# A change to a kernel

A Trainium2 kernel in raw Bass. Each change is traced through the code before it is run; then its result is given, and at the end why.

## The inputs

From the reference program:

~~~python
kernel_name = 'mk_decoder_postln_d2_seqx_r8_21abf2'
~~~

The reference program's inputs, by name, type and shape:

~~~text
x: float32 [2, 512, 128]
ctx_768: float32 [2, 77, 96]
mask_1x1xSxS2_bk0: bool [1, 1, 512, 77]
L0_attn_ln_g: float32 [128]
L0_attn_ln_b: float32 [128]
L0_attn_Wq: float32 [128, 128]
L0_attn_bq: float32 [128]
L0_attn_Wk: float32 [128, 128]
L0_attn_bk: float32 [128]
L0_attn_Wv: float32 [128, 128]
L0_attn_bv: float32 [128]
L0_attn_Wo: float32 [128, 128]
L0_attn_bo: float32 [128]
L0_xattn_ln_gamma: float32 [128]
L0_xattn_ln_beta: float32 [128]
L0_xattn_Wq: float32 [128, 1024]
L0_xattn_Wkv: float32 [96, 2048]
L0_xattn_Wo: float32 [1024, 128]
L0_xattn_bo: float32 [128]
L0_ffn_shared_w1: float32 [512, 128]
L0_ffn_shared_b1: float32 [512]
L0_ffn_shared_w2: float32 [128, 512]
L0_ffn_shared_b2: float32 [128]
L0_ffn_router_w: float32 [8, 128]
L0_ffn_router_b: float32 [8]
L0_ffn_spec_w1: float32 [8, 512, 128]
L0_ffn_spec_b1: float32 [8, 512]
L0_ffn_spec_w2: float32 [8, 128, 512]
L0_ffn_spec_b2: float32 [8, 128]
L1_attn_ln_w: float32 [128]
L1_attn_ln_b: float32 [128]
L1_attn_Wq: float32 [128, 128]
L1_attn_Wk: float32 [128, 128]
L1_attn_Wv: float32 [128, 256]
L1_attn_Wb: float32 [128, 4]
L1_attn_o_norm_w: float32 [64]
L1_attn_Wo: float32 [256, 128]
L1_xattn_Wq: float32 [128, 128]
L1_xattn_bq: float32 [128]
L1_xattn_Wk: float32 [96, 128]
L1_xattn_bk: float32 [128]
L1_xattn_Wv: float32 [96, 128]
L1_xattn_bv: float32 [128]
L1_xattn_Wo: float32 [128, 128]
L1_xattn_bo: float32 [128]
L1_xattn_ln_gamma: float32 [128]
L1_xattn_ln_beta: float32 [128]
L1_ffn_gate_w: float32 [8, 128]
L1_ffn_expert_gate: float32 [8, 352, 128]
L1_ffn_expert_up: float32 [8, 352, 128]
L1_ffn_expert_down: float32 [8, 128, 352]
L1_ffn_shared_gate: float32 [352, 128]
L1_ffn_shared_up: float32 [352, 128]
L1_ffn_shared_down: float32 [128, 352]
~~~

## The kernel

This version passes the check below. Parts that the changes do not touch are left out, as marked.

~~~python
import numpy as np
import concourse.bass as bass
from concourse import mybir
from contextlib import ExitStack
FP = mybir.dt.float32
U32 = mybir.dt.uint32
I32 = mybir.dt.int32
U8 = mybir.dt.uint8
F16 = mybir.dt.float16
ALU = mybir.AluOpType
ACT = mybir.ActivationFunctionType
AX = mybir.AxisListType
P = 128
B, S, D = 2, 512, 128
HT = S // P
NT = B * HT
CTX, CD = 77, 96
XH, XD = 16, 64
XI = XH * XD
E = 8
NE = E + 1
F0 = 512
# ... lines 23 to 25 left out
GH, GK, GV = 4, 32, 64
CH = 32
NC = S // CH
NM = HT * GH
EH = 16
EP = EH * CTX
EK = (EP + P - 1) // P
ARENA = 17600
XS, WS, HS = 2.0 ** 10, 2.0 ** 6, 2.0 ** 4
PASSES = ((0, 0), (0, 1), (1, 0))
WG = 3
MAGIC = float(0x5F3759DF)
COLS = ["a_g", "a_b", "a_bq", "a_bk", "a_bv", "x_g", "x_b", "d_g", "d_b", "e_bq", "d_on"]
ROWS = [("a_bo", 128), ("x_bo", 128), ("f_b2", 128), ("e_bq", 128), ("e_bk", 128), ("e_bv", 128),
        ("e_bo", 128), ("e_g", 128), ("e_b", 128), ("f_rb", 8)]
ROFF = {}
# ... lines 42 to 45 left out
RTOT = _o
TABS = [("ident", 128), ("head8", 128), ("low_incl", 32),
        ("blk_neg", 128), ("head4", GH), ("ehead", EH), ("iota", 8), ("vmask", EK * 144)]
TOFF = {}
# ... lines 50 to 53 left out
TTOT = _o
def program(nc, a):
    ctx = ExitStack()
    with ctx:
        def sb(name, shape, dt=FP):
            return ctx.enter_context(nc.sbuf_tensor(name, shape, dt))
        def sem(name):
            return ctx.enter_context(nc.semaphore(name))
        ps = ctx.enter_context(nc.psum_tensor("ps", [P, 8, 512], FP))
# ... lines 63 to 65 left out
        spread = sb("spread", [CTX, EK * P])
# ... lines 67 to 82 left out
        we = sb("we", [P, 2, 128])
        wekv = sb("wekv", [CD, 256])
        def tab(n):
            return tabs[:, TOFF[n][0]:TOFF[n][0] + TOFF[n][1]]
        def row(n):
            return rows[:, ROFF[n][0]:ROFF[n][0] + ROFF[n][1]]
        def col(n):
            return cols[:, COLS.index(n):COLS.index(n) + 1]
        ident = tab("ident")
        z = sb("z", [P, NT, D])
        xT = sb("xT", [P, B * S])
# ... lines 94 to 106 left out
            def __init__(self):
                self.at = 0
            def __call__(self, *dims):
                n = int(np.prod(dims))
                v = arena[:, self.at:self.at + n]
                self.at += n
                assert self.at <= ARENA, self.at
                names = " ".join(f"d{i}" for i in range(len(dims)))
                if len(dims) > 1:
                    v = v.rearrange(f"p ({names}) -> p {names}", **{f"d{i}": d for i, d in enumerate(dims) if i})
                return v
# ... lines 118 to 140 left out
            "p (b t h w) -> p b t h w", b=2, t=HT, h=GH)
        d_sq = d_u
        inv_a = sb("inv_a", [P, CH * CH])
        inv_x = sb("inv_x", [P, CH * CH])
        inv_t = sb("inv_t", [P, 256])
        mbd = w1f[:, 0:2 * NM * 128].rearrange("p (m j) -> p m j", j=128)
        ybd = w2f[:, 0:2 * NM * 128].rearrange("p (m j) -> p m j", j=128)
        d_T = wx[:, 0:3072].rearrange("p (b w n) -> p b w n", b=2, w=3)
        d_wT = wx[:, 3072:4096].rearrange("p (b n) -> p b n", b=2)
        e_kv = z[0:CTX, :, :].rearrange("p t d -> p (t d)")[:, 0:B * 272].rearrange(
            "p (b n) -> p b n", b=B)
        e_k1 = xT[:, 0:B * CTX].rearrange("p (b k) -> p b k", b=B)
        flat = hid[:, :, :, :].rearrange("p a c n -> p (a c n)")
        e_sq = flat[0:CTX, 0:B * 128].rearrange("p (b n) -> p b n", b=B)
        e_kT = flat[:, 0:B * EP].rearrange("p (b n) -> p b n", b=B)
        e_p = w1f[:, 0:2 * EP].rearrange("p (a n) -> p a n", a=2)
        e_q = w1f[:, B * EP:B * EP + 1024].rearrange("p (b n) -> p b n", b=B)
        e_o = w1f[:, B * EP + 1024:B * EP + 1280].rearrange("p (b n) -> p b n", b=2)
        e_oT = w1f[:, B * EP + 1280:B * EP + 1536].rearrange("p (b n) -> p b n", b=2)
        e_vb = w2f[:, 0:B * EK * 144].rearrange("p (b k n) -> p b k n", b=B, k=EK)
        e_pT = [v.rearrange("p (k n) -> p k n", k=EK)
                for v in (w2f[:, B * EK * 144:B * EK * 144 + EK * 128],
                          arena[:, ARENA - EK * 128:ARENA])]
        VG = [(b, k, min(k + 3, EK)) for b in range(B) for k in range(0, EK, 3)]
        FD = NE * 2 * F1
        FW = FD + NE * 3 * D
        f_gu = arena[:, 0:FD].bitcast(F16).rearrange("p (s e f) -> p s e f", s=2, e=NE)
        f_dn = arena[:, FD:FW].bitcast(F16).rearrange("p (s e f) -> p s e f", s=2, e=NE)
        assert FW + 3 * WG * 2 * F1 <= ARENA - EK * 128
        xs, hp = [], []
        for at0 in (0, FW):
            n = at0 + B * S
            xs.append(arena[:, at0:n].bitcast(F16).rearrange("p (b s n) -> p b s n", b=B, s=2))
            hp.append(arena[:, n:n + 4096 if not at0 else n + 3072].bitcast(F16).rearrange(
                "p (a s c n) -> p a s c n", a=2, s=2, n=512))
        SPLITS = []
        for name, dst, w in (("w1", w1, F0), ("w2", w2, F0), ("f_gu", f_gu, 2 * F1), ("f_dn", f_dn, 3 * D)):
            for k in range(0, NE, WG):
                n = len(SPLITS)
                if name in ("w1", "w2"):
                    stage = hid[:, n % 2, :, :].rearrange("p c n -> p (c n)")[:, 0:WG * w]
                else:
                    o = FW + (n - 6) % 3 * WG * 2 * F1
                    stage = arena[:, o:o + WG * w]
# ... lines 185 to 187 left out
        def s(name):
            if name not in sems:
                sems[name] = sem(name)
            return sems[name]
        LOADS = [("x", res[:, :, :], a["x"].rearrange("(t p) d -> p t d", p=P)),
                 ("tabs", tabs[:, :], a["tabs"]),
# ... lines 194 to 205 left out
                 ("wdo", wdo[:, :, :], a["wdo"]),
                 ("we", we[:, :, :], a["we"]),
                 ("wekv", wekv[:, :], a["wekv"]),
                 ("spread", spread[:, :], a["spread"])]
        def need(eng, *names):
            for n in names:
                eng.wait_ge(s("in_" + n), 16)
        A, X, F, G, EX, H = range(6)
        def turn_bank(use, half):
            return 4 * half + 3 if use == EX else 6 + half
        def nth(use, half):
            return 2 * use + half + 1
        def tok(half):
            return slice(half * S, half * S + S)
        def til(half):
            return slice(half * HT, half * HT + HT)
        NI = NT + 3
        RING = []
        for i in range(NI):
# ... lines 225 to 230 left out
        RAT = {e: n for n, e in enumerate(RING)}
        def ring(n):
            return 3 + n % 3
        def ringed(kind, i, r):
            return 1 + sum(e[0] != "y" for e in RING[:RAT[(kind, i, r)]])
        def ring_free(eng, n):
            if n >= 3:
                kind, i, r = RING[n - 3]
                if kind == "y":
                    eng.wait_ge(s("b_yadd"), i + 1)
                else:
                    eng.wait_ge(s("b_ringed"), ringed(kind, i, r))
        rs = [sm[:, 48:64], sm[:, 448:464], sm[:, 464:480]]
        def r_l(half):
            return sm[:, 64 + 32 * half:96 + 32 * half].rearrange("p (t e) -> p t e", e=E)
        def r_e(half):
            return sm[:, 160 + 32 * half:192 + 32 * half].rearrange("p (t e) -> p t e", e=E)
        block = ctx.enter_context(nc.Block())
        @block.sync
        def _(sp):
            for name, dst, src in LOADS:
                sp.dma_start(dst, src).then_inc(s("in_" + name), 16)
            for n, (src, stage, _) in enumerate(SPLITS):
                if n in (2, 3, 4, 5, 9, 10, 11):
                    sp.wait_ge(s("w_split"), n - 1 if n < 6 else n - 2)
                if n == 6:
                    sp.wait_ge(s("z_ready"), nth(EX, 1))
                sp.dma_start(stage, src).then_inc(s("in_split%d" % n), 16)
            for half in range(2):
                sp.wait_ge(s("out_ready"), half + 1)
                sp.dma_start(a["out"].rearrange("(t p) d -> p t d", p=P)[:, til(half), :],
                             res[:, til(half), :]).then_inc(s("stored"), 16)
            sp.wait_ge(s("stored"), 32)
        @block.gpsimd
        def _(pool):
# ... lines 266 to 269 left out
            def split_up(stage, high, low, done):
                scale = wscale[:, 0:1].unsqueeze(1).to_broadcast(list(stage.shape))
                nc.gpsimd.tensor_tensor(high, stage, scale, ALU.mult)
                highs[0] += 1
                nc.gpsimd.tensor_tensor(stage, stage, scale, ALU.mult).then_inc(s("w_high"), 1)
                pool.wait_ge(s("w_high"), highs[0])
                nc.gpsimd.tensor_tensor(low, stage, high, ALU.subtract).then_inc(s(done), 1)
            def split(n):
                _, stage, dst = SPLITS[n]
                pool.wait_ge(s("in_split%d" % n), 16)
                split_up(stage, dst[:, 0], dst[:, 1], "w_split")
# ... lines 281 to 284 left out
            def weigh(t):
                pool.wait_ge(s("b_rs"), t + 1)
                sc = b_s[:, t % 3, :].rearrange("p (h k) -> p h k", k=CTX)
                nc.gpsimd.tensor_tensor(sc, sc, rs[t % 3].unsqueeze(2).to_broadcast([P, XH, CTX]),
                                        ALU.mult).then_inc(s("b_prob"), 1)
# ... lines 290 to 347 left out
            for n, (b, k0, k1) in enumerate(VG):
                pool.wait_ge(s("e_spread"), n + 1)
                nc.gpsimd.tensor_tensor(e_vb[:, b, k0:k1, :], e_vb[:, b, k0:k1, :], vm[:, k0:k1, :],
                                        ALU.mult).then_inc(s("e_vb"), 1)
            for n in range(6, 12):
                split(n)
# ... lines 354 to 360 left out
        def _(act):
            def turn(use, half, g=None, b=None):
                act.wait_ge(s("turned"), nth(use, half))
                kw = dict(scale=col(g), bias=col(b)) if g else {}
                nc.scalar.activation(xT[:, tok(half)], ps[:, turn_bank(use, half), :], ACT.Identity, **kw).then_inc(
                    s("xT_ready"), 1)
            need(act, "cols")
# ... lines 368 to 393 left out
            def b_exp(t):
                act.wait_ge(s("b_sub"), t + 1)
                nc.scalar.activation(b_s[:, t % 3, :], b_s[:, t % 3, :], ACT.Exp).then_inc(s("b_exp"), 1)
            turn(X, 0, "x_g", "x_b")
            for i in range(NI):
# ... lines 399 to 407 left out
                if 2 <= i < NT + 2:
                    for r in range(4):
                        n = RAT[("pT", i - 2, r)]
                        act.wait_ge(s("b_ring"), n + 1)
                        nc.scalar.activation(
                            b_pT[0:CTX, 4 * r:4 * r + 4, :],
                            ps[0:CTX, ring(n), :].rearrange("p (j n) -> p j n", j=4),
                            ACT.Copy).then_inc(s("b_ringed"), 1)
                if i < NT and i != HT - 1:
                    b_exp(i)
                if 2 <= i < NT + 2:
# ... lines 419 to 422 left out
                    nc.scalar.activation(b_oT[:, t % 2, 0], ps[:, 6:8, :].rearrange("p b (c n) -> p (b c) n", n=128),
                                         ACT.Copy, scale=HS).then_inc(s("b_high"), 1)
            def split_x(which, half):
                use = (F, H)[which]
                turn(use, half)
                act.wait_ge(s("xT_ready"), nth(use, half))
                if which:
                    act.wait_ge(s("w_split"), 12)
                nc.scalar.activation(xs[which][:, half, 0, :], xT[:, tok(half)], ACT.Copy, scale=XS).then_inc(
                    s("x_high"), 1)
            def r_exp(which, half):
                act.wait_ge(s("r_shift"), 2 * which + half + 1)
                nc.scalar.activation(r_e(half), r_e(half), ACT.Exp).then_inc(s("r_exp"), 1)
# ... lines 436 to 481 left out
            nc.scalar.activation(e_kv[:, :, 0:256], ps[0:CTX, 3, :].rearrange("p (b n) -> p b n", b=B),
                                 ACT.Copy).then_inc(s("e_kv"), 1)
            for half in range(2):
                for w in range(3):
                    act.wait_ge(s("d_turn_ps"), 3 * half + w + 1)
                    nc.scalar.activation(d_T[:, half, w, :], ps[:, 4 * half + w, :], ACT.Copy).then_inc(
                        s("d_turn"), 1)
            act.wait_ge(s("d_ab"), 1)
            nc.scalar.activation(d_P.rearrange("p (b t) i -> p b t i", b=8),
                                 ps[:, :, 0:256].rearrange("p b (t w i) -> p b t w i", t=HT, w=2)[:, :, :, 1, :],
                                 ACT.Copy).then_inc(s("d_pt"), 1)
            act.wait_ge(s("e_kT_ps"), 1)
            nc.scalar.activation(e_k1, ps[:, 0, 0:B * CTX].rearrange("p (b k) -> p b k", b=B),
                                 ACT.Copy).then_inc(s("e_k1"), 1)
            for half in range(2):
                act.wait_ge(s("d_uw_ps"), half + 1)
                uw = ps[:, 4 * half:4 * half + 4, 0:384].rearrange("p t (h w) -> p t h w", h=GH)
                for t in range(HT):
                    nc.scalar.activation(d_u[:, half, t, :, :], uw[:, t, :, 0:GV], ACT.Copy)
                    ins = nc.scalar.activation(d_w[:, half, t, :].rearrange("p (h k) -> p h k", h=GH),
                                               uw[:, t, :, GV:96], ACT.Copy)
                ins.then_inc(s("d_uw"), 1)
            for n, half in enumerate((1, 0)):
                act.wait_ge(s("d_wT_ps"), n + 1)
                nc.scalar.activation(d_wT[:, half, :], ps[:, 4 * half, :], ACT.Copy).then_inc(s("d_wT"), 1)
            for t in range(HT):
                act.wait_ge(s("d_o_ps"), t + 1)
                o = ps[:, 6 + t % 2, :].rearrange("p (b n) -> p b n", b=2)
                nc.scalar.activation(d_o[:, :, t, :, :].rearrange("p b h w -> p b (h w)"), o, ACT.Copy)
                nc.scalar.activation(d_sq[:, :, t, :, :].rearrange("p b h w -> p b (h w)"), o,
                                     ACT.Square).then_inc(s("d_sq"), 1)
            for n, (b, k0, k1) in enumerate(VG):
                act.wait_ge(s("e_vb_ps"), n + 1)
                nc.scalar.activation(e_vb[:, b, k0:k1, :],
                                     ps[:, 4 + n % 2, 0:144 * (k1 - k0)].rearrange("p (k n) -> p k n", n=144),
                                     ACT.Copy).then_inc(s("e_spread"), 1)
            for half in range(2):
                for w in range(2):
                    act.wait_ge(s("d_oT_ps"), 2 * half + w + 1)
                    nc.scalar.activation(d_T[:, half, w, :], ps[:, 4 * half + w, :], ACT.Copy).then_inc(
                        s("d_oT"), 1)
            act.wait_ge(s("e_kT"), 2)
            for half in range(2):
                turn(EX, half)
                act.wait_ge(s("e_q_ps"), half + 1)
                nc.scalar.activation(e_q[:, half, :], ps[:, 2 * half, :], ACT.Identity,
                                     bias=col("e_bq")).then_inc(s("e_q"), 1)
            for i in range(NT + 3):
                if i < NT:
                    act.wait_ge(s("e_sc"), i + 1)
                    act.wait_ge(s("e_scale"), i // HT + 1)
                    nc.scalar.activation(e_p[:, i % 2, :].rearrange("p (i k) -> p i k", i=4),
                                         ps[:, 0:4, 0:4 * CTX], ACT.Exp,
                                         scale=sm[:, 256 + i:257 + i]).then_inc(s("e_exp"), 1)
                if 3 <= i:
                    t = i - 3
                    act.wait_ge(s("e_oT_ps"), t + 1)
                    nc.scalar.activation(e_oT[:, t % 2, :], ps[:, 6 + t % 2, 256:384], ACT.Copy).then_inc(
                        s("e_oT"), 1)
                if 1 <= i <= NT:
                    t = i - 1
                    if t >= 2:
                        act.wait_ge(s("e_pv"), t - 1)
                    for r in range(3):
                        n = 3 * t + r
                        act.wait_ge(s("e_pT_ps"), n + 1)
                        if r < 2:
                            ins = nc.scalar.activation(e_pT[t % 2][:, 4 * r:4 * r + 4, :],
                                                       ps[:, 4 + n % 2, :].rearrange("p (k n) -> p k n", k=4),
                                                       ACT.Copy)
                        else:
                            nc.scalar.activation(e_pT[t % 2][:, 8, :], ps[:, 4 + n % 2, 0:128], ACT.Copy)
                            ins = nc.scalar.activation(e_pT[t % 2][0:EP - 9 * 128, 9, :],
                                                       ps[0:EP - 9 * 128, 4 + n % 2, 128:256], ACT.Copy)
                        ins.then_inc(s("e_pT"), 1)
            split_x(1, 0)
            r_exp(1, 0)
            def f_high(n):
                g, c = divmod(n, 3)
                w = F1C[c][1]
                act.wait_ge(s("f_h"), n + 1)
                if g >= 2:
                    act.wait_ge(s("f_y"), g - 1)
                nc.scalar.activation(hp[1][0:w, g % 2, 0, c, :], hid[0:w, g % 2, c, :], ACT.Copy).then_inc(
                    s("f_high"), 1)
            for n in range(6 * NE):
# ... lines 568 to 581 left out
        def _(dve):
            done = [0]
            def link(ins):
                done[0] += 1
                ins.then_inc(s("dve_chain"), 1)
                dve.wait_ge(s("dve_chain"), done[0])
            def bc(ap, shape):
                return ap.to_broadcast(shape)
            def inv_sqrt(v, y, w, last=False):
                link(nc.vector.tensor_scalar(w.bitcast(U32), v.bitcast(U32), 1, None,
                                             ALU.logical_shift_right))
                link(nc.vector.tensor_scalar(y.bitcast(I32), w.bitcast(I32), -1.0, MAGIC, ALU.mult, ALU.add))
                for n in range(3):
                    link(nc.vector.tensor_tensor(w, y, y, ALU.mult))
                    link(nc.vector.scalar_tensor_tensor(w, w, -0.5, v, ALU.mult, ALU.mult))
                    ins = nc.vector.scalar_tensor_tensor(y, w, 1.5, y, ALU.add, ALU.mult)
                    if last and n == 2:
                        return ins
                    link(ins)
            def norm(src, dst, half):
                link(norm_sums(src, half))
                return norm_apply(src, dst, half)
            def norm_sums(src, half):
                for t in range(HT * half, HT * half + HT):
                    ins = nc.vector.bn_stats(bn6[:, t, :], src[:, t, :])
                link(ins)
                for t in range(HT * half, HT * half + HT):
                    ins = nc.vector.bn_aggr(bn2[:, t, :], bn6[:, t, :])
                link(ins)
                v, w, y = rt[:, 0, 0:HT], rt[:, 1, 0:HT], rt[:, 2, 0:HT]
                link(nc.vector.tensor_scalar(v, bn2[:, til(half), 1], 1e-5, None, ALU.add))
                return inv_sqrt(v, y, w, last=True)
            def norm_apply(src, dst, half):
                y = rt[:, 2, 0:HT]
                for t in range(HT):
                    ins = nc.vector.tensor_scalar(dst[:, HT * half + t, :], src[:, HT * half + t, :],
                                                  bn2[:, HT * half + t, 0:1], y[:, t:t + 1],
                                                  ALU.subtract, ALU.mult)
                return ins
            def rowb(n, k):
                return row(n).unsqueeze(1).to_broadcast([P, k, ROFF[n][1]])
            def shift(which, half, extra):
                L, Ex = r_l(half), r_e(half)
                dve.wait_ge(s("r_logit"), 2 * which + half + 1)
                lp = ps[:, 6 + half, 0:HT * E].rearrange("p (t e) -> p t e", e=E)
                if extra is None:
                    link(nc.vector.tensor_copy(L, lp))
                else:
                    link(nc.vector.tensor_tensor(L, lp, rowb(extra, HT), ALU.add))
                m = sm[:, 300:304]
                link(nc.vector.tensor_reduce(m, L, AX.X, ALU.max))
                nc.vector.tensor_tensor(Ex, L, m.unsqueeze(2).to_broadcast([P, HT, E]),
                                        ALU.subtract).then_inc(s("r_shift"), 1)
            def route(which, half, eps):
# ... lines 636 to 658 left out
                for k in range(2):
                    link(nc.vector.tensor_tensor(hit[k], iota,
                                                 at[:, :, k:k + 1].to_broadcast([P, HT, E]), ALU.is_equal))
                    link(nc.vector.tensor_tensor(hit[k], hit[k],
                                                 top[:, :, k:k + 1].to_broadcast([P, HT, E]), ALU.mult))
                nc.vector.tensor_tensor(comb[:, til(half), :], hit[0], hit[1], ALU.add).then_inc(
                    s("r_comb"), 1)
                dve.wait_ge(s("r_comb"), 2 * which + half + 1)
# ... lines 667 to 678 left out
            for half in range(2):
                nc.vector.tensor_tensor(a_prod[:, tok(half)], a_qkv[:, 0, tok(half)], a_kd, ALU.mult).then_inc(
                    s("a_prod"), 1)
            nc.vector.tensor_tensor(a_vd, a_qkv[:, 2, tok(0)], a_qkv[:, 2, tok(1)], ALU.subtract)
# ... lines 683 to 689 left out
            def join(half, bank, name, n):
                dve.wait_ge(s(name), n)
                link(nc.vector.tensor_tensor(pre[:, til(half), :],
                                             ps[:, bank, :].rearrange("p (t d) -> p t d", t=HT),
                                             pre[:, til(half), :], ALU.add))
# ... lines 695 to 701 left out
            def low_x(which, half):
                dve.wait_ge(s("x_high"), 2 * which + half + 1)
                nc.vector.scalar_tensor_tensor(xs[which][:, half, 1, :], xT[:, tok(half)], XS,
                                               xs[which][:, half, 0, :], ALU.mult, ALU.subtract).then_inc(
                    s("x_low"), 1)
            def to_experts(half):
                norm_apply(pre, res, half).then_inc(s("z_ready"), 1)
                dve.wait_ge(s("z_ready"), nth(F, half))
                link(nc.vector.tensor_tensor(pre[:, til(half), :], res[:, til(half), :],
                                             rowb("f_b2", HT), ALU.add))
# ... lines 712 to 753 left out
            def gather(which, half, e, bank):
                for t in range(HT * half, HT * half + HT):
                    y = ps[:, bank, 128 * (t % HT):128 * (t % HT) + 128]
                    if e == 0:
                        ins = nc.vector.scalar_tensor_tensor(pre[:, t, :], y, 1.0 / (WS * HS), pre[:, t, :],
                                                             ALU.mult, ALU.add)
                    else:
                        ins = nc.vector.scalar_tensor_tensor(pre[:, t, :], y, comb[:, t, e - 1:e],
                                                             pre[:, t, :], ALU.mult, ALU.add)
                return ins
            def c_low(g):
                for c in range(C0):
                    dve.wait_ge(s("c_high"), C0 * g + c + 1)
                    nc.vector.scalar_tensor_tensor(hp[0][:, g % 2, 1, c, :], hid[:, g % 2, c, :], HS,
                                                   hp[0][:, g % 2, 0, c, :], ALU.mult,
                                                   ALU.subtract).then_inc(s("c_low"), 1)
            route(0, 0, 0.0)
            def twice(half):
                nc.vector.tensor_tensor(pre[:, til(half), :], res[:, til(half), :], res[:, til(half), :],
                                        ALU.add)
# ... lines 774 to 824 left out
            link(nc.vector.memset(e_kv[:, :, 256:272], 1.0))
            dve.wait_ge(s("e_kv"), 1)
            o = ROFF["e_bk"][0]
            link(nc.vector.tensor_tensor(e_kv[:, :, 0:256], e_kv[:, :, 0:256],
# ... lines 829 to 846 left out
            def at(buf, off, *dims):
                row_len = int(np.prod(buf.shape[1:]))
                return bass.AP(tensor=buf[:, :].tensor, offset=off,
                               ap=[[row_len, P]] + [list(d) for d in dims])
# ... lines 851 to 868 left out
                        def piece(v, n):
                            buf, o, si, sk, sj, sg = v
                            if g > ni:
                                return at(buf, o + si * n, (sg, g), (sk, nk), (sj, nj))
                            return at(buf, o + sg * n, (si, ni), (sk, nk), (sj, nj))
# ... lines 874 to 894 left out
            def d_square_sums(t):
                dve.wait_ge(s("d_sq"), t + 1)
                return nc.vector.tensor_reduce(vv.rearrange("p (b t h) -> p b t h", b=2, t=HT)[:, :, t, :],
                                               d_sq[:, :, t, :, :], AX.X, ALU.add)
            def d_less_ws(t):
                dve.wait_ge(s("d_ws"), t + 1)
                u = d_u[:, :, t, :, :].rearrange("p b h w -> p b (h w)")
                nc.vector.tensor_tensor(u, u, ps[:, 4 + t % 2, :].rearrange("p (b n) -> p b n", b=2),
                                        ALU.subtract).then_inc(s("d_u"), 1)
# ... lines 904 to 918 left out
            for half in range(2):
                o = d_o[:, half, :, :, :].rearrange("p t h w -> p (t h) w")
                nc.vector.tensor_tensor(
                    o, o, yy[:, NM * half:NM * half + NM].unsqueeze(2).to_broadcast([P, NM, GV]),
                    ALU.mult).then_inc(s("d_on"), 1)
            for half in range(2):
                join(half, 4 * half + 2, "d_y", half + 1)
                norm(pre, res, half).then_inc(s("z_ready"), 1)
            for half in range(2):
                dve.wait_ge(s("e_qt_ps"), half + 1)
                nc.vector.tensor_tensor(z[:, til(half), :],
                                        ps[:, 2 * half + 1, :].rearrange("p (t d) -> p t d", t=HT),
                                        rowb("e_bq", HT), ALU.add).then_inc(s("e_qt"), 1)
            dve.wait_ge(s("e_qt"), 2)
            for half in range(2):
                qp = z[:, til(half), :]
                link(nc.vector.tensor_tensor(pre[:, til(half), :], qp, qp, ALU.mult))
                vv, ww, yy = rt[:, 0, 0:HT], rt[:, 1, 0:HT], rt[:, 2, 0:HT]
                link(nc.vector.tensor_reduce(vv, pre[:, til(half), :], AX.X, ALU.add))
                link(nc.vector.tensor_scalar(vv, vv, 1e-24, None, ALU.max))
                inv_sqrt(vv, yy, ww)
                nc.vector.tensor_scalar(sm[:, 256 + HT * half:260 + HT * half], yy, 8.0 ** -0.5, None,
                                        ALU.mult).then_inc(s("e_scale"), 1)
                link(nc.vector.tensor_tensor(pre[:, til(half), :], qp, rowb("e_bo", HT), ALU.add))
            def e_tail(half, step):
                hs = til(half)
                if step == 0:
                    link(norm(pre, z, half))
                elif step == 1:
                    link(nc.vector.tensor_tensor(z[:, hs, :], z[:, hs, :], rowb("e_g", HT), ALU.mult))
                    link(nc.vector.tensor_tensor(z[:, hs, :], z[:, hs, :], rowb("e_b", HT), ALU.add))
                    link(nc.vector.tensor_tensor(pre[:, hs, :], z[:, hs, :], res[:, hs, :], ALU.add))
                else:
                    norm(pre, res, half).then_inc(s("z_ready"), 1)
                    dve.wait_ge(s("z_ready"), nth(H, half))
                    link(nc.vector.tensor_copy(pre[:, hs, :], res[:, hs, :]))
# ... lines 955 to 974 left out
            def f_acc(g):
                dve.wait_ge(s("f_y"), g + 1)
                gather(1, g // NE, g % NE, 4 + g % 2).then_inc(s("f_acc"), 1)
                dve.wait_ge(s("f_acc"), g + 1)
                if g == NE or g == 2 * NE - 1:
                    norm(pre, res, g // NE if g > NE else 0).then_inc(s("out_ready"), 1)
            for g in range(2 * NE):
                for c in range(3):
# ... lines 983 to 1002 left out
        def _(pe):
            mm = nc.tensor.matmul
            def turn(use, half, src):
                pe.wait_ge(s("z_ready"), nth(use, half))
                for t in range(HT):
                    ins = nc.tensor.transpose(ps[:, turn_bank(use, half), 128 * t:128 * t + 128],
                                              src[:, HT * half + t, :], ident)
                ins.then_inc(s("turned"), 1)
            need(pe, "tabs")
            for half in range(2):
# ... lines 1013 to 1016 left out
                for j in range(3):
                    mm(ps[:, 3 * half + j, :], wa[:, j, :], xT[:, tok(half)], start=True, stop=True).then_inc(
                        s("a_qkv_ps"), 1)
            for half in range(2):
                pe.wait_ge(s("a_prod"), half + 1)
                mm(ps[:, 3 * half, :], tab("head8"), a_prod[:, tok(half)], start=True, stop=True).then_inc(
                    s("a_gap"), 1)
            need(pe, "ctxT", "wxkv")
# ... lines 1025 to 1047 left out
            def b_queries(half):
                if half == 0:
                    pe.wait_ge(s("xT_ready"), nth(X, 0))
                for r in range(8):
                    n = RAT[("q", half, r)]
                    ring_free(pe, n)
                    mm(ps[:, ring(n), :], wxq[:, 128 * r:128 * r + 128], xT[:, tok(half)],
                       start=True, stop=True).then_inc(s("b_ring"), 1)
            def b_scores(t):
                if t % HT == 0:
                    pe.wait_ge(s("b_ringed"), ringed("q", t // HT, 7))
                if t >= 1:
                    pe.wait_ge(s("b_max"), t)
                for r in range(8):
                    ins = mm(ps[:, r // 3, 2 * CTX * (r % 3):2 * CTX * (r % 3 + 1)],
                             b_q[:, r, 128 * (t % HT):128 * (t % HT) + 128],
                             b_kT[:, r, t // HT, :, :].rearrange("p a k -> p (a k)"), start=True, stop=True)
                ins.then_inc(s("b_sc"), 1)
            def b_turn_p(t):
                pe.wait_ge(s("b_prob"), t + 1)
                for r in range(4):
                    n = RAT[("pT", t, r)]
                    ring_free(pe, n)
                    for j in range(4):
                        h = 4 * r + j
                        ins = nc.tensor.transpose(ps[0:CTX, ring(n), 128 * j:128 * j + 128],
                                                  b_s[:, t % 3, CTX * h:CTX * h + CTX], ident)
                    ins.then_inc(s("b_ring"), 1)
            def b_values(t):
                pe.wait_ge(s("b_ringed"), ringed("pT", t, 3))
                if t >= 1:
                    pe.wait_ge(s("b_low"), t)
                else:
                    pe.wait_ge(s("xT_ready"), nth(X, 1))
                for h in range(XH):
                    q, k = XD * (h % 2), 128 * (h // 2 % 4)
                    ins = mm(ps[q:q + XD, 6 + h // 8, k:k + 128], b_v[0:CTX, t // HT, XD * h:XD * h + XD],
                             b_pT[0:CTX, h, :], start=True, stop=True, tile_position=(0, q))
                ins.then_inc(s("b_pv"), 1)
            def b_project(t):
                n = RAT[("y", t, 0)]
                if t == 0:
                    pe.wait_ge(s("b_wo"), 1)
                ring_free(pe, n)
                pe.wait_ge(s("b_low"), t + 1)
                for k in range(8):
                    for i, (p, q) in enumerate(PASSES):
                        ins = mm(ps[:, ring(n), 0:128], b_oT[:, t % 2, p, k, :], b_wo[:, q, k, :],
                                 start=(k == 0 and i == 0), stop=(k == 7 and i == 2))
                ins.then_inc(s("b_ring"), 1)
# ... lines 1098 to 1113 left out
            def logits(which, half):
                pe.wait_ge(s("xT_ready"), nth(H if which else F, half))
                for t in range(HT):
                    ins = mm(ps[:, 6 + half, E * t:E * t + E],
                             xT[:, S * half + 128 * t:S * half + 128 * t + 128], router[:, which, :],
                             start=True, stop=True)
                ins.then_inc(s("r_logit"), 1)
            need(pe, "router", "fb2")
            logits(0, 0)
            def c_hidden(g):
                half, e = divmod(g, NE)
                if e == 0:
                    pe.wait_ge(s("x_low"), half + 1)
                    pe.wait_ge(s("w_split"), 6)
                for c in range(C0):
                    if g >= 1:
                        pe.wait_ge(s("c_h"), C0 * (g - 1) + c + 1)
                    for i, (p, q) in enumerate(PASSES):
                        ins = mm(ps[:, c, :], w1[:, p, e, 128 * c:128 * c + 128], xs[0][:, half, q, :],
                                 start=(i == 0), stop=(i == 2))
                    ins.then_inc(s("c_h_ps"), 1)
# ... lines 1135 to 1147 left out
            def d_project(half):
                pe.wait_ge(s("xT_ready"), nth(G, half))
                if half == 0:
                    need(pe, "wd")
                    pe.wait_ge(s("c_h"), C0 * 2 * NE)
                for t in range(HT):
                    mm(ps[:, 4 * half + t, :], xT[:, S * half + 128 * t:S * half + 128 * t + 128],
                       wd[:, 0:512], start=True, stop=True).then_inc(s("d_qkv"), 1)
            def d_betas(half):
                pe.wait_ge(s("d_silu"), HT * half + 1)
                for t in range(HT):
                    ins = mm(ps[:, 4 * half, 4 * t:4 * t + 4],
                             xT[:, S * half + 128 * t:S * half + 128 * t + 128], wd[:, 512:516],
                             start=True, stop=True)
                ins.then_inc(s("d_beta_ps"), 1)
# ... lines 1163 to 1197 left out
            def d_turns(half):
                pe.wait_ge(s("d_norm"), half + 1)
                for w in range(3):
                    for t in range(HT):
                        src = (d_qk[:, half, t, 4:8, :], d_P[:, NM * half + GH * t:NM * half + GH * t + GH, :], d_qk[:, half, t, 0:4, :])[w]
                        ins = nc.tensor.transpose(ps[:, 4 * half + w, 128 * t:128 * t + 128], src, ident)
                    ins.then_inc(s("d_turn_ps"), 1)
            for half in range(2):
                d_turns(half)
                pe.wait_ge(s("d_turn"), 3 * half + 3)
                if half == 0:
                    pe.wait_ge(s("e_kv"), 1)
                for h in range(GH):
                    q = slice(GK * h, GK * h + GK)
# ... lines 1212 to 1233 left out
            def d_turn_w(half):
                for t in range(HT):
                    ins = nc.tensor.transpose(ps[:, 4 * half, 128 * t:128 * t + 128], d_w[:, half, t, :], ident)
                ins.then_inc(s("d_wT_ps"), 1)
# ... lines 1238 to 1252 left out
            def d_new(n):
                t, c = divmod(n, 4)
                q = slice(CH * c, CH * c + CH)
                if n >= 2:
                    pe.wait_ge(s("d_state"), n - 1)
                for b in range(2):
                    for h in range(GH):
                        mm(ps[GK * h:GK * h + GK, 2 * (n % 2) + b, 0:GV], d_qk[q, b, t, 4 + h, :],
                           d_u[q, b, t, h, :], start=True, stop=False, tile_position=(CH * c, GK * h),
                           skip_group_check=True)
            def d_against_state(n):
                t, c = divmod(n, 4)
                if c == 0 and t >= 2:
                    pe.wait_ge(s("d_u"), t - 1)
                    pe.wait_ge(s("d_sq"), t - 1)
                pe.wait_ge(s("d_diag"), n + 1)
                for b in range(2):
                    ins = mm(ps[CH * c:CH * c + CH, 4 + t % 2, 256 * b:256 * b + 256],
                             d_wT[:, b, CH * n:CH * n + CH], sbd[:, n % 2, b, :],
                             start=(b == 0), stop=True, tile_position=(0, CH * c), skip_group_check=True)
                if c == 3:
                    ins.then_inc(s("d_ws"), 1)
                for b in range(2):
                    ins = mm(ps[CH * c:CH * c + CH, 6 + t % 2, 256 * b:256 * b + 256],
                             d_T[:, b, 2, CH * n:CH * n + CH], sbd[:, n % 2, b, :],
                             start=(b == 0), stop=False, tile_position=(0, CH * c), skip_group_check=True)
                ins.then_inc(s("d_against"), 1)
            def d_within(t):
                if t == 0:
                    pe.wait_ge(s("d_pbd"), 1)
                pe.wait_ge(s("d_u"), t + 1)
                for b in range(2):
                    for h in range(GH):
                        k = GV * (GH * b + h)
                        ins = mm(ps[:, 6 + t % 2, k:k + GV], pbd[:, NM * b + HT * h + t, :], d_u[:, b, t, h, :],
                                 start=False, stop=True, skip_group_check=True)
                ins.then_inc(s("d_o_ps"), 1)
            pe.wait_ge(s("d_wT"), 2)
            d_new(0)
            for n in range(NC - 1):
# ... lines 1293 to 1295 left out
                for b in range(2):
                    ins = mm(ps[:, 2 * (n % 2) + b, 0:GV], mbd[:, NM * b + HT * c + t, :], d_S[:, n, b, :],
                             start=False, stop=True, skip_group_check=True)
                ins.then_inc(s("d_step"), 1)
                if n + 1 < NC - 1:
                    d_new(n + 1)
                if n >= 1:
                    d_against_state(n - 1)
                if n >= 6 and c == 2:
                    d_within(t - 1)
            d_against_state(NC - 2)
            d_against_state(NC - 1)
            d_within(HT - 1)
            for n, (b, k0, k1) in enumerate(VG):
                if n >= 2:
                    pe.wait_ge(s("e_spread"), n - 1)
                for k in range(k0, k1):
                    ins = mm(ps[:, 4 + n % 2, 144 * (k - k0):144 * (k - k0) + 144],
                             spread[:, 128 * k:128 * k + 128], e_kv[:, b, 128:272], start=True, stop=True)
                ins.then_inc(s("e_vb_ps"), 1)
            pe.wait_ge(s("d_wdo"), 1)
            for half in range(2):
                pe.wait_ge(s("d_on"), half + 1)
                if half == 1:
                    pe.wait_ge(s("e_spread"), len(VG))
                for w in range(2):
                    for t in range(HT):
                        ins = nc.tensor.transpose(
                            ps[:, 4 * half + w, 128 * t:128 * t + 128],
                            d_o[:, half, t, 2 * w:2 * w + 2, :].rearrange("p h d -> p (h d)"), ident)
                    ins.then_inc(s("d_oT_ps"), 1)
                pe.wait_ge(s("d_oT"), 2 * half + 2)
                for t in range(HT):
                    for w in range(2):
                        ins = mm(ps[:, 4 * half + 2, 128 * t:128 * t + 128],
                                 d_T[:, half, w, 128 * t:128 * t + 128], wdo[:, w, :],
                                 start=(w == 0), stop=(w == 1))
                ins.then_inc(s("d_y"), 1)
            need(pe, "we")
            for half in range(2):
                turn(EX, half, res)
                pe.wait_ge(s("xT_ready"), nth(EX, half))
                mm(ps[:, 2 * half, :], we[:, 0, :], xT[:, tok(half)], start=True, stop=True).then_inc(
                    s("e_q_ps"), 1)
                for t in range(HT):
                    ins = mm(ps[:, 2 * half + 1, 128 * t:128 * t + 128],
                             xT[:, S * half + 128 * t:S * half + 128 * t + 128], we[:, 0, :],
                             start=True, stop=True)
                ins.then_inc(s("e_qt_ps"), 1)
            pe.wait_ge(s("e_q"), 2)
            pe.wait_ge(s("e_qt"), 2)
            pe.wait_ge(s("e_kT"), 2)
            pe.wait_ge(s("e_vb"), len(VG))
            for i in range(NT + 3):
                if i < NT:
                    if i >= 1:
                        pe.wait_ge(s("e_exp"), i)
                    half, t = divmod(i, HT)
                    for k in range(4):
                        ins = mm(ps[:, k, 0:4 * CTX], e_q[:, half, 128 * t:128 * t + 128],
                                 e_kT[:, half, 4 * CTX * k:4 * CTX * (k + 1)], start=True, stop=True)
                    ins.then_inc(s("e_sc"), 1)
                if 3 <= i:
                    t = i - 3
                    pe.wait_ge(s("e_o"), t + 1)
                    nc.tensor.transpose(ps[:, 6 + t % 2, 256:384], e_o[:, t % 2, :], ident).then_inc(
                        s("e_oT_ps"), 1)
                if 2 <= i < NT + 2:
                    t = i - 2
                    pe.wait_ge(s("e_pT"), 3 * t + 3)
                    if t >= 2:
                        pe.wait_ge(s("e_yadd"), t - 1)
                    for k in range(EK):
                        w = min(128, EP - 128 * k)
                        ins = mm(ps[:, 6 + t % 2, 0:144], e_pT[t % 2][0:w, k, :], e_vb[0:w, t // HT, k, :],
                                 start=(k == 0), stop=(k == EK - 1))
                    ins.then_inc(s("e_pv"), 1)
                if 3 <= i:
                    t = i - 3
                    pe.wait_ge(s("e_oT"), t + 1)
                    mm(ps[:, 6 + t % 2, 384:512], e_oT[:, t % 2, :], we[:, 1, :], start=True,
                       stop=True).then_inc(s("e_y"), 1)
                if i == NT + 2:
                    pe.wait_ge(s("e_yadd"), NT - 1)
                    turn(H, 0, res)
                if 1 <= i <= NT:
                    t = i - 1
                    pe.wait_ge(s("e_exp"), t + 1)
                    for r in range(3):
                        n = 3 * t + r
                        if n >= 2:
                            pe.wait_ge(s("e_pT"), n - 1)
                        for k in range(4 * r, min(4 * r + 4, EK)):
                            w = min(128, EP - 128 * k)
                            ins = nc.tensor.transpose(ps[0:w, 4 + n % 2, 128 * (k - 4 * r):128 * (k - 4 * r) + 128],
                                                      e_p[:, t % 2, 128 * k:128 * k + w], ident)
                        ins.then_inc(s("e_pT_ps"), 1)
            logits(1, 0)
            def f_hidden(g):
                half, e = divmod(g, NE)
                if e == 0:
                    pe.wait_ge(s("x_low"), 2 + half + 1)
                for c, (f, w) in enumerate(F1C):
                    n = 3 * g + c
                    for up, free, full in ((0, "f_silu", "f_gate_ps"), (1, "f_h", "f_up_ps")):
                        if n >= 2:
                            pe.wait_ge(s(free), n - 1)
                        for i, (p, q) in enumerate(PASSES):
                            ins = mm(ps[0:w, 2 * (n % 2) + up, :], f_gu[:, p, e, F1 * up + f:F1 * up + f + w],
                                     xs[1][:, half, q, :], start=(i == 0), stop=(i == 2))
# ... lines 1406 to 1445 left out
    spread = (np.arange(CTX)[:, None] == r[None, :] % CTX) & (r[None, :] < EP)
    return tabs, spread.astype(np.float32)
def kernel(**inputs):
# ... lines 1449 to 1451 left out
    tabs, spread = tables()
# ... lines 1453 to 1487 left out
    for name, v in a.items():
        v = np.ascontiguousarray(v)
        arrays["in_" + name] = v
        args[name] = nc.dram_tensor("in_" + name, v.shape, mybir.dt.from_np(v.dtype), kind="ExternalInput").ap()
    args["out"] = nc.dram_tensor("out_x", (B * S, D), FP, kind="ExternalOutput").ap()
# ... lines 1493 to 1496 left out
~~~

## The check

Each version is built for the chip and then run in the instruction-level simulator with its race detector on. The run must end, and the outputs must be finite and agree with the reference within bounds. A version can fail by a data race, a semaphore race, a deadlock, NaN or inf, wrong values, a read of memory that it has not written, or a refusal by the build. The simulator fills memory that was never written with NaN and refuses most reads of bytes that still belong to an earlier tile.

## Change 1, to the kernel above

~~~diff
--- before.py
+++ after.py
@@ -147,8 +147,7 @@
         ybd = w2f[:, 0:2 * NM * 128].rearrange("p (m j) -> p m j", j=128)
         d_T = wx[:, 0:3072].rearrange("p (b w n) -> p b w n", b=2, w=3)
         d_wT = wx[:, 3072:4096].rearrange("p (b n) -> p b n", b=2)
-        e_kv = z[0:CTX, :, :].rearrange("p t d -> p (t d)")[:, 0:B * 272].rearrange(
-            "p (b n) -> p b n", b=B)
+        e_kv = sb("e_kv", [CTX, B, 272])
         e_k1 = xT[:, 0:B * CTX].rearrange("p (b k) -> p b k", b=B)
         flat = hid[:, :, :, :].rearrange("p a c n -> p (a c n)")
         e_sq = flat[0:CTX, 0:B * 128].rearrange("p (b n) -> p b n", b=B)
@@ -161,6 +160,7 @@
         e_pT = [v.rearrange("p (k n) -> p k n", k=EK)
                 for v in (w2f[:, B * EK * 144:B * EK * 144 + EK * 128],
                           arena[:, ARENA - EK * 128:ARENA])]
+        VB = -(-EK // 3)
         VG = [(b, k, min(k + 3, EK)) for b in range(B) for k in range(0, EK, 3)]
         FD = NE * 2 * F1
         FW = FD + NE * 3 * D
@@ -212,7 +212,9 @@
                 eng.wait_ge(s("in_" + n), 16)
         A, X, F, G, EX, H = range(6)
         def turn_bank(use, half):
-            return 4 * half + 3 if use == EX else 6 + half
+            return (3, 5)[half] if use == EX else 6 + half
+        EQ = (0, 6)
+        EQT = (1, 7)
         def nth(use, half):
             return 2 * use + half + 1
         def tok(half):
@@ -510,11 +512,14 @@
                 nc.scalar.activation(d_o[:, :, t, :, :].rearrange("p b h w -> p b (h w)"), o, ACT.Copy)
                 nc.scalar.activation(d_sq[:, :, t, :, :].rearrange("p b h w -> p b (h w)"), o,
                                      ACT.Square).then_inc(s("d_sq"), 1)
-            for n, (b, k0, k1) in enumerate(VG):
-                act.wait_ge(s("e_vb_ps"), n + 1)
-                nc.scalar.activation(e_vb[:, b, k0:k1, :],
-                                     ps[:, 4 + n % 2, 0:144 * (k1 - k0)].rearrange("p (k n) -> p k n", n=144),
-                                     ACT.Copy).then_inc(s("e_spread"), 1)
+            def e_spread(b):
+                for n in range(VB * b, VB * b + VB):
+                    _, k0, k1 = VG[n]
+                    act.wait_ge(s("e_vb_ps"), n + 1)
+                    nc.scalar.activation(e_vb[:, b, k0:k1, :],
+                                         ps[:, 4 + n % 2, 0:144 * (k1 - k0)].rearrange("p (k n) -> p k n", n=144),
+                                         ACT.Copy).then_inc(s("e_spread"), 1)
+            e_spread(0)
             for half in range(2):
                 for w in range(2):
                     act.wait_ge(s("d_oT_ps"), 2 * half + w + 1)
@@ -524,7 +529,7 @@
             for half in range(2):
                 turn(EX, half)
                 act.wait_ge(s("e_q_ps"), half + 1)
-                nc.scalar.activation(e_q[:, half, :], ps[:, 2 * half, :], ACT.Identity,
+                nc.scalar.activation(e_q[:, half, :], ps[:, EQ[half], :], ACT.Identity,
                                      bias=col("e_bq")).then_inc(s("e_q"), 1)
             for i in range(NT + 3):
                 if i < NT:
@@ -533,6 +538,8 @@
                     nc.scalar.activation(e_p[:, i % 2, :].rearrange("p (i k) -> p i k", i=4),
                                          ps[:, 0:4, 0:4 * CTX], ACT.Exp,
                                          scale=sm[:, 256 + i:257 + i]).then_inc(s("e_exp"), 1)
+                if i == 0:
+                    e_spread(1)
                 if 3 <= i:
                     t = i - 3
                     act.wait_ge(s("e_oT_ps"), t + 1)
@@ -925,13 +932,11 @@
                 join(half, 4 * half + 2, "d_y", half + 1)
                 norm(pre, res, half).then_inc(s("z_ready"), 1)
             for half in range(2):
+                qp = z[:, til(half), :]
                 dve.wait_ge(s("e_qt_ps"), half + 1)
-                nc.vector.tensor_tensor(z[:, til(half), :],
-                                        ps[:, 2 * half + 1, :].rearrange("p (t d) -> p t d", t=HT),
+                nc.vector.tensor_tensor(qp, ps[:, EQT[half], :].rearrange("p (t d) -> p t d", t=HT),
                                         rowb("e_bq", HT), ALU.add).then_inc(s("e_qt"), 1)
-            dve.wait_ge(s("e_qt"), 2)
-            for half in range(2):
-                qp = z[:, til(half), :]
+                dve.wait_ge(s("e_qt"), half + 1)
                 link(nc.vector.tensor_tensor(pre[:, til(half), :], qp, qp, ALU.mult))
                 vv, ww, yy = rt[:, 0, 0:HT], rt[:, 1, 0:HT], rt[:, 2, 0:HT]
                 link(nc.vector.tensor_reduce(vv, pre[:, til(half), :], AX.X, ALU.add))
@@ -1306,18 +1311,21 @@
             d_against_state(NC - 2)
             d_against_state(NC - 1)
             d_within(HT - 1)
-            for n, (b, k0, k1) in enumerate(VG):
-                if n >= 2:
-                    pe.wait_ge(s("e_spread"), n - 1)
-                for k in range(k0, k1):
-                    ins = mm(ps[:, 4 + n % 2, 144 * (k - k0):144 * (k - k0) + 144],
-                             spread[:, 128 * k:128 * k + 128], e_kv[:, b, 128:272], start=True, stop=True)
-                ins.then_inc(s("e_vb_ps"), 1)
+            def e_values(b):
+                for n in range(VB * b, VB * b + VB):
+                    _, k0, k1 = VG[n]
+                    if n >= 2:
+                        pe.wait_ge(s("e_spread"), n - 1)
+                    for k in range(k0, k1):
+                        ins = mm(ps[:, 4 + n % 2, 144 * (k - k0):144 * (k - k0) + 144],
+                                 spread[:, 128 * k:128 * k + 128], e_kv[:, b, 128:272], start=True, stop=True)
+                    ins.then_inc(s("e_vb_ps"), 1)
+            e_values(0)
             pe.wait_ge(s("d_wdo"), 1)
             for half in range(2):
                 pe.wait_ge(s("d_on"), half + 1)
                 if half == 1:
-                    pe.wait_ge(s("e_spread"), len(VG))
+                    pe.wait_ge(s("e_spread"), VB)
                 for w in range(2):
                     for t in range(HT):
                         ins = nc.tensor.transpose(
@@ -1335,26 +1343,29 @@
             for half in range(2):
                 turn(EX, half, res)
                 pe.wait_ge(s("xT_ready"), nth(EX, half))
-                mm(ps[:, 2 * half, :], we[:, 0, :], xT[:, tok(half)], start=True, stop=True).then_inc(
+                mm(ps[:, EQ[half], :], we[:, 0, :], xT[:, tok(half)], start=True, stop=True).then_inc(
                     s("e_q_ps"), 1)
                 for t in range(HT):
-                    ins = mm(ps[:, 2 * half + 1, 128 * t:128 * t + 128],
+                    ins = mm(ps[:, EQT[half], 128 * t:128 * t + 128],
                              xT[:, S * half + 128 * t:S * half + 128 * t + 128], we[:, 0, :],
                              start=True, stop=True)
                 ins.then_inc(s("e_qt_ps"), 1)
-            pe.wait_ge(s("e_q"), 2)
-            pe.wait_ge(s("e_qt"), 2)
+            pe.wait_ge(s("e_q"), 1)
+            pe.wait_ge(s("e_qt"), 1)
             pe.wait_ge(s("e_kT"), 2)
-            pe.wait_ge(s("e_vb"), len(VG))
             for i in range(NT + 3):
                 if i < NT:
                     if i >= 1:
                         pe.wait_ge(s("e_exp"), i)
                     half, t = divmod(i, HT)
+                    if i == HT:
+                        pe.wait_ge(s("e_q"), 2)
                     for k in range(4):
                         ins = mm(ps[:, k, 0:4 * CTX], e_q[:, half, 128 * t:128 * t + 128],
                                  e_kT[:, half, 4 * CTX * k:4 * CTX * (k + 1)], start=True, stop=True)
                     ins.then_inc(s("e_sc"), 1)
+                if i == 0:
+                    e_values(1)
                 if 3 <= i:
                     t = i - 3
                     pe.wait_ge(s("e_o"), t + 1)
@@ -1362,6 +1373,11 @@
                         s("e_oT_ps"), 1)
                 if 2 <= i < NT + 2:
                     t = i - 2
+                    if t == 0:
+                        pe.wait_ge(s("e_q"), 2)
+                        pe.wait_ge(s("e_qt"), 2)
+                    if t % HT == 0:
+                        pe.wait_ge(s("e_vb"), VB * (t // HT + 1))
                     pe.wait_ge(s("e_pT"), 3 * t + 3)
                     if t >= 2:
                         pe.wait_ge(s("e_yadd"), t - 1)
@@ -1381,6 +1397,8 @@
                 if 1 <= i <= NT:
                     t = i - 1
                     pe.wait_ge(s("e_exp"), t + 1)
+                    if t == 0:
+                        pe.wait_ge(s("e_spread"), len(VG))
                     for r in range(3):
                         n = 3 * t + r
                         if n >= 2:
~~~

### Trace

1. The hunks in order.
 - `e_kv` stops being a view of `z` and becomes `sb("e_kv", [CTX, B, 272])`.
 - `VB = -(-EK // 3)` is added.
 - `turn_bank` for EX goes from banks 3, 7 to 3, 5. `EQ = (0, 6)` and `EQT = (1, 7)` replace `2 * half` and `2 * half + 1`.
 - ACT: the loop over VG becomes `e_spread(b)`, with batch 0 in the old place and batch 1 after the exp of i = 0. `e_q` is read from `EQ[half]`.
 - DVE: the two EX loops merge, and `wait_ge(s("e_qt"), 2)` becomes `half + 1`.
 - PE: `e_values(b)` is split in the same way. Before `d_oT` half 1 the wait is `e_spread >= VB`.
 - PE, EX products: the new banks. The waits before the score loop drop to `e_q >= 1` and `e_qt >= 1`, and the `e_vb` wait leaves.
 - PE, score loop: new waits at i == HT, at t == 0 and t % HT == 0 of the PV stage, and `e_spread >= len(VG)` before the first probability transpose.

2. Counts. EP = 16·77 = 1232, so EK = 10 and VB = 4. VG has k starts 0, 3, 6, 9 per batch, 8 groups in all. `range(VB * b, VB * b + VB)` gives n = 0..3 and 4..7, and `VG[n]` has its first field equal to b in both ranges. Every group is covered once.

3. `e_kv`. The batch 1 matmuls now read `e_kv[:, b, 128:272]` after DVE may already have written `z[:, til(half), :]`. Would the old alias be destroyed? Yes, but the new buffer is separate. Its bytes are written under the same name: `memset(e_kv[:, :, 256:272], 1.0)` and the ACT copy into `e_kv[:, :, 0:256]`, followed by the DVE bias add. Together these cover all 272 columns. The DVE-to-PE handoff that follows lies in omitted lines, but those lines are unchanged and `e_values(0)` keeps its place. The operand starts at partition 0 with 77 rows, as `spread` does. Every printed use slices three dimensions, which the tensor allows.

4. Space. The tensor adds 2·272·4 = 2176 bytes per partition. The Trainium skill gives about 208 KiB usable. The arena takes 70400 bytes, but many tensors sit in omitted lines, so no total can be formed. This stays a residual risk. The tensor also shares its name with the semaphore `e_kv`. They are made by different calls, and nothing printed shows one namespace.

5. EX products, half 0. The turn fills bank 3 after `z_ready >= 9`. Bank 0 held `d_oT` half 0, and PE has waited `d_oT >= 2`; bank 1 likewise. So writes to banks 0, 1 and 3 follow their readers.

6. EX products, half 1. Bank 5 last held the w = 1 transposes of `d_oT` half 1. ACT copied them, and PE waited `d_oT >= 4` before `d_y`. Bank 6 held `d_y` of half 1. DVE's `join` reads `4 * half + 2` = 6 and links before the norm that raises `z_ready` to 10, and `turn(EX, 1, res)` waits for 10. Bank 7 last held `d_o` for odd t; those ACT reads precede `d_sq`, then `d_on`, which PE has waited for. Meanwhile ACT may read bank 0 and DVE bank 1, both outside 5, 6 and 7. No bank is shared.

7. `d_oT` half 1 with the weaker wait. It writes banks 4 and 5 after `e_spread >= 4`. Only groups 0..3 have used those banks by then, and ACT's `e_spread(0)` reads exactly those four. The weaker count is enough.

8. First scores, i = 0, banks 0..3. Bank 0: `e_q >= 1` means ACT has read it. Bank 1: `e_qt >= 1` means DVE has read it. Bank 2: `d_y` half 0 was read by the join before `z_ready` 9. Bank 3: read before `xT_ready` 9. The half 1 readers are on banks 5, 6 and 7. `e_q[:, 0, :]` is complete at count 1. At i = 4, `e_q[:, 1, :]` is guarded by `if i == HT: pe.wait_ge(s("e_q"), 2)`.

9. `e_values(1)` after the i = 0 scores. n = 4 takes bank 4 and waits `e_spread >= 3`. n = 5 takes bank 5, with `e_spread >= 4`; its old content was the EX turn of half 1, which ACT read before `xT_ready` 10, already waited by PE. n = 6 waits `e_spread >= 5`, n = 7 waits 6. Can this lock? ACT is in the order EX turns, `e_q`, `e_sc >= 1`, `e_scale >= 1`, exp, then `e_spread(1)`. `e_sc` was raised before `e_values(1)`, and `e_scale` needs only DVE after `e_qt_ps >= 1`. ACT then reaches group 4 on `e_vb_ps >= 5`, which PE raises without needing group 4's copy. The chain advances.

10. Loop i = 1. PE waits `e_exp >= 1`, issues scores, then waits `e_exp >= 1` and `e_spread >= 8` before transposes n = 0 and 1 into banks 4 and 5. Without that last wait the transposes could overwrite groups 6 and 7; with it both banks have been read. ACT reaches its `e_pT` part of i = 1 only after `e_spread(1)`, and its exp of i = 1 needs scores already issued. No cycle.

11. PV stage. t = 0 at i = 2 writes bank 6 after `e_q >= 2` (ACT's read of bank 6) and `e_qt >= 2` (DVE's read of bank 7, used by t = 1). `e_vb >= 4` covers batch 0's masked values; t = 4 waits `e_vb >= 8`. GpSimd's loop raises `e_vb` in VG order after `e_spread` n + 1, so 4 means batch 0 alone. ACT's writes to `e_vb[:, 1]` and PE's reads of `e_vb[0:w, 0]` are disjoint. The GpSimd splits 6..11 follow all eight products as before and are only delayed.

12. DVE merge. Half 0 now overwrites `rt` without waiting for `e_qt_ps >= 2`. Is the `norm_apply` of half 1, which reads `rt[:, 2]` and raises `z_ready` without a link, finished? `rt` is written only after the half 0 add's `e_qt >= 1` has been met, and after the square's link. That add is later in VectorE's queue, which the Trainium skill calls strict FIFO, and it says the next op starts after the pipe empties. Its caveat concerns a read after write with nothing between; here the hazard is a write after read, with several completed waited operations between. `norm_sums` closes itself the same way. The half 1 square of `pre` waits `e_qt_ps >= 2`, which follows `z_ready` 10.

13. DVE within the merged body. Half 0's `e_scale` reads `yy`, then the linked `pre` add follows, then half 1's add and wait, before `rt` is rewritten. Column ranges 256..259 and 260..263 of `sm` are separate, and ACT at i < 4 needs only `e_scale >= 1`. `e_tail` touches `z` after both halves. `e_qt`, `e_q`, `e_spread` and `e_vb` each have one incrementing engine in the printed lines, so counts stay unambiguous.

14. Weighing. The riskiest new access is PE's batch 1 spread into banks 4 and 5 between score and transpose work; `pe.wait_ge(s("e_spread"), len(VG))` and the earlier `xT_ready` wait close it. The moved `z` write is closed by the separate `e_kv`. What remains is the unseen SBUF total, where 2176 bytes could be refused. The forecast is that the version should pass.

Verdict before the run: it passes the check (chance of passing: 86 in 100).

### Result

The version passed the check.

## Why change 1 passed

A near version failed with a data race:

~~~text
RaceCondition: Single-core race (core 0)
WRITE(z) without proper synchronization with prior op READ(z) which is PE instruction #2252, but this WRITE is only synchronized with PE instructions through #2242.
Prior Instruction I-6128 :  PE Matmult out=[dt.float32@ps_set+2848:[[4096, 128], [1, 144]]] in=[dt.float32@z_set+400:[[1024, 77], [1, 144]], dt.float32@spread_set+640:[[1280, 77], [1, 128]]] start_tensor_calc=True stop_tensor_calc=True tile_size=(128, 128) tile_position=(0, 0)  update:S[e_vb_ps]++1
[cut]
~~~

From that version to this one:

~~~diff
--- before.py
+++ after.py
@@ -148,6 +148,5 @@
         d_T = wx[:, 0:3072].rearrange("p (b w n) -> p b w n", b=2, w=3)
         d_wT = wx[:, 3072:4096].rearrange("p (b n) -> p b n", b=2)
-        e_kv = z[0:CTX, :, :].rearrange("p t d -> p (t d)")[:, 0:B * 272].rearrange(
-            "p (b n) -> p b n", b=B)
+        e_kv = sb("e_kv", [CTX, B, 272])
         e_k1 = xT[:, 0:B * CTX].rearrange("p (b k) -> p b k", b=B)
         flat = hid[:, :, :, :].rearrange("p a c n -> p (a c n)")
~~~

The place most likely to break was `e_kv`. `e_values(1)` now issues after the first scores, so PE still reads batch 1 of `e_kv` while DVE writes `z[:, til(half), :]`. The line that keeps this right is `e_kv = sb("e_kv", [CTX, B, 272])`.

The near version kept the alias into `z`. Its message names a read at `z_set+400` over 144 columns: 272 + 128, batch 1, columns 400 to 543. `ps_set+2848` is bank 5, column 288, and `spread_set+640` is k = 5, so this is the last matmul of group n = 5.

The printed part of the message does not name the writer. It is likely DVE's half 1 write of columns 512 to 1023, which waits only `e_qt_ps` 2. From that increment to the named read are 4 scores and two groups of 3 matmuls, 10 in all, matching #2242 to #2252. Nothing orders the two.

Half 0's write, columns 0 to 511, is ordered before the reads by `e_qt >= 1` and overwrites columns 400 to 511.

The unchanged kernel had the alias too, but issued every spread matmul before the EX products that raise `e_qt_ps`.

The deciding rule, that a write must be ordered after a prior read, is from the message.

On a chip. No chip run of this version is shown, and a pass in the simulator leaves that open.

The trace in hindsight. Step 3 decided it: it asks "Would the old alias be destroyed?" and closes on the separate buffer.



Step 14 calls the spread into banks 4 and 5 "the riskiest new access" and puts `z` second; the near run shows the `z` bytes were where it broke, though both were closed. Step 12 cites the pipe emptying but leaves out the Trainium skill's remark that an op not held starts earlier; its queue order and linked operations carry the point.

Step 3's handoff after the bias add and step 4's total rested on left-out lines. The pass settles, for the build and simulator, the space doubt and the shared name `e_kv`.

To carry over. When matmuls are moved later past another engine's write, check whether their operand is a view of the buffer being written, and whether the writer's wait covers the moved reads or the operand now has its own storage.
